# A change to a kernel

A Trainium2 kernel in Tile. Each change is traced through the code before it is run; then its result is given, and at the end why.

## The inputs

From the reference program:

~~~python
kernel_name = 'mk_hybrid_d1_jaxref_r8_02cb15'
~~~

The reference program's inputs, by name, type and shape:

~~~text
L0_attn_a_x: float32 [2, 1024, 256]
L0_attn_a_w_qkv: float32 [256, 288]
L0_attn_a_b_qkv: float32 [288]
L0_attn_a_w_fc: float32 [256, 256]
L0_attn_a_b_fc: float32 [256]
L0_attn_b_Wq: float32 [256, 256]
L0_attn_b_Wk: float32 [256, 256]
L0_attn_b_Wv: float32 [256, 256]
L0_attn_b_Wo: float32 [256, 256]
L0_ffn_w12: float32 [8, 256, 256]
L0_ffn_w3: float32 [8, 256, 128]
L0_ffn_router_w: float32 [8, 256]
L0_ffn_expert_bias: float32 [8]
L0_ffn_sw1: float32 [1024, 256]
L0_ffn_sw2: float32 [1024, 256]
L0_ffn_sw3: float32 [256, 1024]
~~~

## The kernel

This version passes the check below. Parts that the changes do not touch are left out, as marked.

~~~python
from collections import deque
from contextlib import ExitStack
from functools import partial
import numpy as np
import concourse.bass as bass
import concourse.tile as tile
from concourse import mybir
from concourse.masks import make_identity
from concourse._compat import with_exitstack
F32 = mybir.dt.float32
I32 = mybir.dt.int32
AF = mybir.ActivationFunctionType
ALU = mybir.AluOpType
AX = mybir.AxisListType
P = 128
BATCH, SEQ, E = 2, 1024, 256
H, D = 16, 16
NG = 4
TB = 512
# ... lines 20 to 26 stand in the diff
ENGINES = {
    mybir.EngineType.PE,
    mybir.EngineType.DVE,
    mybir.EngineType.Activation,
    mybir.EngineType.Pool,
    mybir.EngineType.SP,
}
SLOPES = [0.5 ** (h * 8.0 / H) for h in range(1, H + 1)]
@with_exitstack
def tile_block(ctx: ExitStack, tc: tile.TileContext, a: dict, out: bass.AP):
    nc = tc.nc
    const = ctx.enter_context(tc.tile_pool(name="const", bufs=1))
    lnp = ctx.enter_context(tc.tile_pool(name="ln", bufs=3))
    ap = ctx.enter_context(tc.tile_pool(name="attn", bufs=2))
    dp = ctx.enter_context(tc.tile_pool(name="attn_dr", bufs=2, space=bass.MemoryType.DRAM))
    fp = ctx.enter_context(tc.tile_pool(name="ffn", bufs=2))
    pool = ctx.enter_context(tc.tile_pool(name="psum", bufs=1, space=bass.MemoryType.PSUM))
    xs = []
    for tb in range(NTB):
        t = const.tile([P, TB // P, E], F32, tag=f"x{tb}", name=f"x{tb}")
        nc.sync.dma_start(t, a["x"][tb * TB : (tb + 1) * TB, :].rearrange("(t p) d -> p t d", p=P))
        xs.append(t)
# ... lines 49 to 54 left out
    def attention_weights(s, eng):
        w = {}
        for n in ("wk", "wv"):
            src = a[f"{s}_{n}"]
            w[n] = load(f"{s}_{n}", [P, src.shape[0] // P, src.shape[1]], rows(src), eng)
        w["bias"] = load(f"{s}_bias", list(a[f"{s}_bias"].shape), a[f"{s}_bias"], eng)
        return w
    def load_over(w, n, eng):
        src = a[f"{'ab'[w]}_{n}"]
        t = const.tile([P, src.shape[0] // P, src.shape[1]], F32, tag=n, name=f"{'ab'[w]}_{n}")
# ... lines 65 to 72 left out
    w_r = load("router", [P, EC, NX], rows(a["router"]), nc.gpsimd)
    e_bias = load("ebias", [P, NX], a["ebias"].partition_broadcast(P), nc.gpsimd)
# ... lines 75 to 78 left out
    hidden_keys = const.tile([P, TB], F32, tag="hidden", name="hidden")
    nc.gpsimd.memset(hidden_keys, 0.0)
    nc.gpsimd.affine_select(
        out=hidden_keys[:, TB - P : TB],
        in_=hidden_keys[:, TB - P : TB],
        compare_op=ALU.is_ge,
        fill=NEG,
# ... lines 86 to 89 left out
    later_keys = const.tile([P, P], F32, tag="later", name="later")
    nc.gpsimd.memset(later_keys, 0.0)
    nc.gpsimd.affine_select(
        out=later_keys,
        in_=later_keys,
        compare_op=ALU.is_ge,
        fill=NEG,
        base=0,
        pattern=[[1, P]],
        channel_multiplier=-1,
    )
    lower = const.tile([P, NX, NX], F32, tag="lower", name="lower")
    nc.gpsimd.memset(lower, 1.0)
    nc.gpsimd.affine_select(
        out=lower, in_=lower, compare_op=ALU.is_gt, fill=0.0, base=0, pattern=[[1, NX], [-1, NX]], channel_multiplier=0
    )
    before = const.tile([P, P], F32, tag="before", name="before")
    nc.gpsimd.memset(before, 1.0)
    nc.gpsimd.affine_select(
        out=before, in_=before, compare_op=ALU.is_gt, fill=0.0, base=0, pattern=[[1, P]], channel_multiplier=-1
# ... lines 110 to 115 stand in the diff
    nc.gpsimd.iota(row_at, pattern=[[0, 1]], base=0, channel_multiplier=1, allow_small_or_imprecise_dtypes=True)
    sorted_x = [dp.tile([NT * P, E], F32, tag=f"sx{i}", name=f"sx{i}", bufs=1) for i in range(2)]
    sorted_y = [dp.tile([NT * P, E], F32, tag=f"sy{i}", name=f"sy{i}", bufs=1) for i in range(2)]
    zeros = hidden_keys[:, 0:E]
    for t in sorted_x:
        nc.gpsimd.dma_start(t.rearrange("(j p) d -> p j d", p=P), zeros.unsqueeze(1).broadcast_to([P, NT, E]))
    nc.gpsimd.tensor_scalar(w_3, w_3, 0.5, None, ALU.mult)
    ps = [pool.tile([P, 2, 512], F32, tag=f"ps{i}", name=f"ps{i}") for i in range(4)]
    pairs, halves = deque(range(4)), []
    def one():
        if not halves:
            n, _ = two()
            halves.extend([(n, 0), (n, 1)])
        n, j = halves.pop(0)
        return (n, j), ps[n][:, j, :]
    def free_one(at):
        halves.insert(0, at)
        n = at[0]
        if (n, 0) in halves and (n, 1) in halves:
            halves.remove((n, 0))
            halves.remove((n, 1))
            pairs.append(n)
    turns_of = [0] * 4
    def two():
        n = pairs.popleft()
        turns_of[n] += 1
        return n, ps[n]
    def alone(at, ins):
        n, j = at
        own = ins.ins.engine
        key = f"bank{n}_{turns_of[n]}_"
        tc.add_to_no_dep_group(f"{key}{j}_{own}", ins.ins)
        for e in (mybir.EngineType.PE, mybir.EngineType.DVE, mybir.EngineType.Activation):
            if e != own:
# ... lines 150 to 156 stand in the diff
        later.append([steps, f])
    def chain(*steps):
        def add(i):
# ... lines 160 to 166 stand in the diff
        add(0)
    def layernorm_pieces(s, tb, xh):
        x = xs[tb]
        nt = TB // P
        st = lnp.tile([P, nt, 6], F32, tag="st", name=f"st{s}_{tb}")
        mv = lnp.tile([P, nt, 2], F32, tag="mv", name=f"mv{s}_{tb}")
        rstd = lnp.tile([P, nt], F32, tag="rstd", name=f"rstd{s}_{tb}")
        def stats(t):
            nc.vector.bn_stats(st[:, t, :], x[:, t, :])
            nc.vector.bn_aggr(mv[:, t, :], st[:, t, :])
        ve = lnp.tile([P, nt], F32, tag="ve", name=f"ve{s}_{tb}")
        tmp = lnp.tile([P, nt], F32, tag="tmp", name=f"tmp{s}_{tb}")
        def guess():
            nc.vector.tensor_scalar(ve, mv[:, :, 1], 1e-5, None, ALU.add)
            nc.vector.tensor_scalar(rstd.bitcast(I32), ve.bitcast(I32), 1, None, ALU.arith_shift_right)
            nc.vector.tensor_scalar(
                rstd.bitcast(I32), rstd.bitcast(I32), -1.0, float(0x5F3759DF), ALU.mult, ALU.add
            )
        def newton():
            nc.vector.scalar_tensor_tensor(tmp, ve, -0.5, rstd, ALU.mult, ALU.mult)
            nc.vector.tensor_tensor(tmp, tmp, rstd, ALU.mult)
            nc.vector.scalar_tensor_tensor(rstd, tmp, 1.5, rstd, ALU.add, ALU.mult)
        def apply(t):
            h = lnp.tile([P, E], F32, tag=f"xh{s % 2}", name=f"xh{s}_{tb}_{t}", bufs=8 if s % 2 else 4)
# ... lines 191 to 193 left out
            xh.append(h)
        r = [(0.55, partial(stats, t)) for t in range(nt)] + [(0.5, guess)] + [(0.5, newton)] * 3
        return r + [(0.25, partial(apply, t)) for t in range(nt)]
    xts, xhs, turning = {}, {}, []
    def turn(s, tb, c, xh):
        if c == 0:
            xts[s, tb] = lnp.tile([P, EC, TB], F32, tag=f"xt{s % 2}", name=f"xt{s}_{tb}", bufs=1 + s % 2)
        xt = xts[s, tb]
        n, pt = one()
        for t in range(TB // P):
            alone(n, nc.tensor.transpose(pt[:, t * P : (t + 1) * P], xh[t][:, c * P : (c + 1) * P], ident))
        if c == 0:
            alone(n, nc.vector.tensor_copy(xt[:, c, :], pt))
        else:
            alone(n, nc.scalar.copy(xt[:, c, :], pt))
        free_one(n)
    def normalize(s, tb, then):
        xh = xhs[s, tb] = []
# ... lines 212 to 218 stand in the diff
    LAG = 10
    units = [(w, tb, g4) for w in range(2) for tb in range(NTB) for g4 in range(NG)]
    qs, ks, vs, maxima = {}, {}, {}, {}
    def multi_query(w):
        return w == 0
    def key_tile(w, tb, g4):
        return ks[w, tb, 0 if multi_query(w) else g4]
    def queries(w, tb, g4):
        n, pq = one()
        for c in range(EC):
            alone(n, nc.tensor.matmul(
                pq,
                ws[w]["wq"][:, c, g4 * P : (g4 + 1) * P],
                xts[2 * w, tb][:, c, :],
                start=(c == 0),
                stop=(c == EC - 1),
            ))
        at = g4 if multi_query(w) else g4 * 2 + tb % 2
        q = ap.tile([P, TB], F32, tag="q", name=f"q{w}{tb}{g4}", bufs=5)
        qs[w, tb, g4] = q
        alone(n, nc.scalar.activation(q, pq, AF.Identity, bias=ws[w]["bias"][:, at : at + 1], scale=D**-0.5))
        free_one(n)
    def keys(w, tb, g4):
        n, pk = one()
        for c in range(EC):
            alone(n, nc.tensor.matmul(
# ... lines 245 to 250 left out
        k = ap.tile([P, TB], F32, tag="k", name=f"k{w}{tb}{g4}", bufs=8)
        ks[w, tb, g4] = k
        nb = ws[w]["bias"].shape[1]
        alone(n, nc.scalar.activation(k, pk, AF.Identity, bias=ws[w]["bias"][:, nb - 1 : nb]))
        free_one(n)
        if not multi_query(w):
            cols = slice(tb % 2 * TB, (tb % 2 + 1) * TB)
            for j, r in enumerate((R_LO, R_HI)):
                nc.gpsimd.dma_start(k[r:P:32, :], a["ramp"][j, cols].partition_broadcast(4))
    def values(w, tb, k0, vb, nh):
        nk = TB // P
        if k0 == 0:
            v = ap.tile([P, nk, nh, D + 1], F32, tag=f"v{w}", name=f"v{w}{tb}", bufs=3)
# ... lines 264 to 268 left out
        for i in range(vb):
            kt = k0 + i
            for c in range(EC):
                alone(n, nc.tensor.matmul(
# ... lines 273 to 278 left out
        if multi_query(w):
            alone(n, nc.vector.tensor_tensor(
                v[:, :, 0, 0:D], pv[:, :, 0, :], bv.unsqueeze(1).broadcast_to([P, nk, D]), ALU.add
            ))
        else:
            alone(n, nc.vector.tensor_copy(v[:, k0 : k0 + vb, :, 0:D], pv))
        free_one(n)
    def pieces(w, tb, g4):
        r = [partial(queries, w, tb, g4)]
        if not multi_query(w) or g4 == 0:
            r.append(partial(keys, w, tb, g4))
        if g4 == 0:
            nh = 1 if multi_query(w) else H
            vb = min(TB // P, TB // (nh * D))
            r += [partial(values, w, tb, k0, vb, nh) for k0 in range(0, TB // P, vb)]
# ... lines 294 to 300 left out
    def max_scores(n, t, ck, pr):
        w, tb, g4 = units[n]
        if t == ck == pr == 0:
            maxima[n] = (
                ap.tile([P, NG, TB // P], F32, tag="nm", name=f"nm{n}", bufs=3),
                ap.tile([P, NG, TB // P], F32, tag="mx", name=f"mx{n}", bufs=3),
            )
        wd = (t + 1) * P if ck == tb % 2 else TB
        return heads(pr, qs[w, tb, g4], t * P, key_tile(w, tb - tb % 2 + ck, g4), 0, wd)
    def max_read(n, t, ck, pr, ns, pair):
        w, tb, g4 = units[n]
        nm, mx = maxima[n]
        if ck == tb % 2:
            wd = (t + 1) * P
            for j in range(2):
                h = 2 * pr + j
                junk = ap.tile([P, TB], F32, tag="junk", name=f"junk{n}_{t}_{h}", bufs=1)
                nc.vector.tensor_tensor_reduce(
                    junk[:, 0:wd],
                    pair[:, j, 0:wd],
                    hidden_keys[:, TB - wd : TB],
                    -1.0,
                    -NEG,
                    ALU.add,
                    ALU.min,
                    nm[:, h, t : t + 1],
                )
# ... lines 328 to 336 stand in the diff
        row = ap.tile([NG * 4, P], F32, tag="row", name=f"row{n}", bufs=1)
        alone(bank, nc.scalar.copy(row, pm))
        free_one(bank)
        nc.sync.dma_start(qs[w, tb, g4][R_SHIFT:P:32, :].rearrange("p (t i) -> p t i", i=P), row)
    def first_query(n, kb):
        return max(0, kb - 4 * (units[n][1] % 2)) * P
    def exp_scores(n, kb, pr):
        w, tb, g4 = units[n]
        k = key_tile(w, tb - tb % 2 + kb // 4, g4)
        return heads(pr, k, kb % 4 * P, qs[w, tb, g4], first_query(n, kb), TB)
    def exp_read(n, kb, pr, ns, pair, e):
        w, tb, g4 = units[n]
        c0 = first_query(n, kb)
        diagonal = kb >= 4 * (tb % 2)
        for j in range(2):
            if diagonal and not multi_query(w) and SLOPES[g4 * 4 + 2 * pr + j] * P > 80:
                blk = pair[:, j, c0 : c0 + P]
                nc.vector.tensor_tensor(blk, blk, later_keys, ALU.add)
        nc.scalar.activation(e[:, 2 * pr : 2 * pr + 2, c0:TB], pair[:, :, c0:TB], AF.Exp)
        pairs.append(ns)
        if diagonal:
            blk = e[:, 2 * pr : 2 * pr + 2, c0 : c0 + P]
            nc.gpsimd.affine_select(
# ... lines 360 to 362 left out
                fill=0.0,
# ... lines 364 to 368 left out
    def weigh(n, k0, es):
        w, tb, g4 = units[n]
        v = vs[w, tb - tb % 2 + k0 // 4]
        bank, av = one()
        for i, e in enumerate(es):
            c0 = first_query(n, k0 + i)
            for g in range(4):
                alone(bank, nc.tensor.matmul(
                    av[g * 32 : g * 32 + D + 1, c0:TB],
                    v[:, i, 0 if multi_query(w) else g4 * 4 + g, :],
                    e[:, g, c0:TB],
# ... lines 380 to 382 left out
        if k0 == 0:
            u = ap.tile([P, TB], F32, tag="u", name=f"u{n}", bufs=2)
            alone(bank, nc.scalar.copy(u, av))
            parts[n] = u
        else:
            u = parts[n]
            alone(bank, nc.vector.tensor_tensor(u, u, av, ALU.add))
        free_one(bank)
        if k0 == 4 * (tb % 2):
            gather(n, parts.pop(n))
    outs, done = {}, {}
    def gather(n, u):
        w, tb, g4 = units[n]
        if g4 % 2 == 0:
            outs[w, tb] = (
                ap.tile([P, TB], F32, tag="uc", name=f"uc{n}", bufs=3),
                ap.tile([P, TB], F32, tag="rb", name=f"rb{n}", bufs=2),
            )
        uc, rb = outs[w, tb]
        den = ap.tile([P, 16], F32, tag="den", name=f"den{n}", bufs=2)
# ... lines 403 to 407 left out
        after(2, partial(divide, n, den, uc, rb))
    def divide(n, den, uc, rb):
        w, tb, g4 = units[n]
        nc.vector.reciprocal(den, den)
        row = dp.tile([4, TB], F32, tag="dr", name=f"dr{n}", bufs=2)
# ... lines 413 to 416 left out
        if g4 % 2 == 1:
            after(2, partial(multiply, n, uc, rb))
    def multiply(n, uc, rb):
        w, tb, g4 = units[n]
        nc.gpsimd.tensor_tensor(uc, uc, rb, ALU.mult)
        done.setdefault((w, tb), []).append(uc)
        if g4 == NG - 1:
            for t in range(0, TB // P, 2):
                queue.append(partial(project, w, tb, t))
            queue.append(partial(start_ffn, w, tb))
            if (w, tb) == (0, NTB - 1):
                queue.append(partial(load_over, 1, "wo", nc.sync))
    def project(w, tb, t0):
        n, po = one()
        po = po.rearrange("p (k d) -> p k d", k=2)
        for k in range(2):
            for g in range(2):
                alone(n, nc.tensor.matmul(
                    po[:, k, :],
                    done[w, tb][g][:, (t0 + k) * P : (t0 + k + 1) * P],
                    ws[w]["wo"][:, g, :],
                    start=(g == 0),
                    stop=(g == 1),
                ))
# ... lines 441 to 456 stand in the diff
        def small(x, shape):
            return fp.tile(shape, F32, tag=x, name=f"{x}{n}", bufs=1)
        sg, sel, rank, top = (small(x, [P, nt, NX]) for x in ("sg", "sel", "rank", "top"))
        tot = small("tot", [P, nt])
        full = [P, nt, NX, NX]
        gt, eq = small("gt", full), small("eq", full)
        other = sel.unsqueeze(2).broadcast_to(full)
        own = sel.unsqueeze(3).broadcast_to(full)
        def scores():
            bank, pr = one()
            pr = pr[:, 0 : nt * NX].rearrange("p (t e) -> p t e", e=NX)
            for t in range(nt):
                for c in range(EC):
                    mm = nc.tensor.matmul(
                        pr[:, t, :], xt[:, c, t * P : (t + 1) * P], w_r[:, c, :], start=(c == 0), stop=(c == EC - 1)
                    )
                    alone(bank, mm)
            alone(bank, nc.scalar.activation(sg, pr, AF.Tanh, scale=0.5))
            free_one(bank)
        def selection():
            nc.vector.tensor_scalar(sg, sg, 0.5, 0.5, ALU.mult, ALU.add)
            nc.vector.tensor_tensor(sel, sg, e_bias.unsqueeze(1).broadcast_to([P, nt, NX]), ALU.add)
# ... lines 479 to 482 left out
        def equal_before():
            nc.vector.tensor_tensor(eq, eq, lower.unsqueeze(1).broadcast_to(full), ALU.mult)
        def ranks():
            nc.vector.tensor_tensor(gt, gt, eq, ALU.add)
            nc.vector.tensor_reduce(rank, gt, AX.X, ALU.add)
        def best():
            nc.vector.tensor_scalar(m0, rank, 0.5, None, ALU.is_lt)
            nc.vector.tensor_scalar(m1, rank, 1.0, None, ALU.is_equal)
            nc.vector.scalar_tensor_tensor(top, rank, 1.5, sg, ALU.is_lt, ALU.mult)
        def shares():
            nc.vector.tensor_reduce(tot, top, AX.X, ALU.add)
            nc.vector.tensor_scalar(tot, tot, 1e-9, None, ALU.add)
            nc.vector.reciprocal(tot, tot)
            nc.vector.scalar_tensor_tensor(
                cw, top, 0.5, tot.unsqueeze(2).broadcast_to([P, nt, NX]), ALU.mult, ALU.mult
            )
        def chosen():
            then()
            vector.append((0.7, shares))
        v = [(selection, 0.35), (better, 0.45), (equal, 0.45), (equal_before, 0.45), (ranks, 0.9), (best, 0.55)]
        chain((queue, scores), *[(vector, x, us) for x, us in v], (vector, chosen, 0.0))
    counts = [const.tile([P, 2 - i, 4 + SEQ // P, NX], F32, tag=f"counts{i}", name=f"counts{i}") for i in range(2)]
# ... lines 505 to 511 stand in the diff
        both, at = small("both", [P, nt, NX]), small("at", [P, nt, NX])
        tiles, first, end = (small(x, [P, NX]) for x in ("tiles", "first", "end"))
        tiles_i = end.bitcast(I32)
        part = small("part", [P, NX, NX])
        mine = small("gt", [P, 2, nt, NX])
        row = small("row", [P, 2, nt])
        past, expert = small("eq", [P, NT, NX]), small("expert", [P, NT])
        pos = fp.tile([P, 2, nt], I32, tag="pos", name=f"pos{f}", bufs=2)
        share = fp.tile([P, 2, nt], F32, tag="share", name=f"share{f}", bufs=2)
        wrow = fp.tile([P, NT], I32, tag="wrow", name=f"wrow{f}", bufs=2)
        placed[f] = pos, share, wrow
        a0, a1 = counts
        def either():
            nc.vector.tensor_tensor(both, picked[:, 0, :, :], picked[:, 1, :, :], ALU.add)
        def counting():
            bank, pc = one()
            pc = pc[:, 0 : 2 * nt * NX]
            for k, lhs in enumerate((ones, before)):
                mm = nc.tensor.matmul(
                    pc[:, k * nt * NX : (k + 1) * nt * NX],
                    lhs,
                    both.rearrange("p t e -> p (t e)"),
                    start=True,
# ... lines 535 to 552 stand in the diff
            nc.vector.scalar_tensor_tensor(
                at, first.unsqueeze(1).broadcast_to([P, nt, NX]), float(P), at, ALU.mult, ALU.add
            )
        def pick(what, to):
            nc.vector.tensor_tensor(mine, picked, what.unsqueeze(1).broadcast_to([P, 2, nt, NX]), ALU.mult)
            nc.vector.tensor_reduce(to, mine, AX.X, ALU.add)
# ... lines 559 to 570 stand in the diff
        def weights():
# ... lines 572 to 578 stand in the diff
    def by_row(ap):
# ... lines 580 to 592 stand in the diff
    def load_block(i):
        if i < len(blocks):
            w = fp.tile([P, EC, 2 * P], F32, tag="w12", name=f"w{i}", bufs=3)
            nc.sync.dma_start(w, a["w12"][i % NS])
            loaded[i] = w
    hs = {}
    def gate(i):
        ln, tb, c = blocks[i]
        load_block(i + 2)
        bank, pg = one()
        for k in range(EC):
            mm = nc.tensor.matmul(pg, loaded[i][:, k, 0:P], xts[ln, tb][:, k, :], start=(k == 0), stop=(k == EC - 1))
            alone(bank, mm)
        h = fp.tile([P, TB], F32, tag="h", name=f"h{i}", bufs=5)
        alone(bank, nc.scalar.activation(h, pg, AF.Tanh, scale=0.5))
        alone(bank, nc.vector.scalar_tensor_tensor(h, h, 1.0, pg, ALU.add, ALU.mult))
        free_one(bank)
        hs[i] = h
    def linear(i):
        ln, tb, c = blocks[i]
        w = loaded.pop(i)
        bank, pl = one()
        for k in range(EC):
            mm = nc.tensor.matmul(pl, w[:, k, P : 2 * P], xts[ln, tb][:, k, :], start=(k == 0), stop=(k == EC - 1))
            alone(bank, mm)
        alone(bank, nc.vector.tensor_tensor(hs[i], hs[i], pl, ALU.mult))
        free_one(bank)
    def shared_out(i0, t0):
        ln, tb, c0 = blocks[i0]
        bank, po = one()
        po = po.rearrange("p (k d) -> p k d", k=2)
        for k in range(2):
            cols = slice((t0 + k) * P, (t0 + k + 1) * P)
            for i in range(4):
                alone(bank, nc.tensor.matmul(po[:, k, :], hs[i0 + i][:, cols], w_3[:, c0 + i, :], start=(i == 0), stop=(i == 3)))
        x = xs[tb][:, t0 : t0 + 2, :]
# ... lines 629 to 644 stand in the diff
            nc.sync.dma_start(
                xr[:, 0:n, :], sorted_x[f % 2][j0 : j0 + n * P, :].rearrange("(k p) d -> p k d", p=P)
# ... lines 647 to 656 stand in the diff
            for c in range(EC):
                alone(bank, nc.tensor.transpose(pt[:, c, k, :], xr[:, k, c * P : (c + 1) * P], ident))
        xt = fp.tile([P, EC, 2, P], F32, tag="xst", name=f"xst{f}_{g}", bufs=2)
        alone(bank, nc.vector.tensor_copy(xt[:, :, 0:n, :], pt[:, :, 0:n, :]))
        free_one(bank)
# ... lines 662 to 671 stand in the diff
                    cols = slice(c * E + j * P, c * E + (j + 1) * P)
                    mm = nc.tensor.matmul(
                        gu[:, j, k, :], w[:, cols], xt[:, c, k, :], start=(c == 0), stop=(c == EC - 1)
                    )
                    alone(bank, mm)
        h = fp.tile([P, 2, P], F32, tag="ht", name=f"ht{f}_{g}", bufs=2)
        alone(bank, nc.scalar.activation(h[:, 0:n, :], gu[:, 0, 0:n, :], AF.Tanh, scale=0.5))
        alone(
            bank,
            nc.vector.scalar_tensor_tensor(h[:, 0:n, :], h[:, 0:n, :], 1.0, gu[:, 0, 0:n, :], ALU.add, ALU.mult),
        )
        alone(bank, nc.vector.tensor_tensor(h[:, 0:n, :], h[:, 0:n, :], gu[:, 1, 0:n, :], ALU.mult))
        free_one(bank)
# ... lines 685 to 694 stand in the diff
        alone(bank, nc.scalar.copy(y[:, 0:n, :], py[:, 0:n, :]))
        free_one(bank)
        j0 = 2 * g * P
        nc.sync.dma_start(
            sorted_y[f % 2][j0 : j0 + n * P, :].rearrange("(k p) d -> p k d", p=P), y[:, 0:n, :]
        )
    def collect(f, t):
# ... lines 702 to 717 stand in the diff
        if done_parts[ln, tb] == 2:
            if ln == 1:
                normalize(2, tb, partial(ready.add, (1, tb)))
# ... lines 721 to 732 stand in the diff
    def next_ffn():
# ... lines 734 to 740 stand in the diff
        i0 = ((ln // 2) * NTB + tb) * NS
        r, late = [], []
        for c in range(c0, c0 + 4):
            r += [(1.7, partial(gate, i0 + c)), (1.7, partial(linear, i0 + c))]
        return r, [(3.4, partial(shared_out, i0 + c0, t)) for t in range(0, TB // P, 2)]
    def shared_end(ln, tb):
# ... lines 747 to 794 stand in the diff
    max_steps, exp_steps = [], []
    for n, (w, tb, g4) in enumerate(units):
        max_steps += [(n, t, ck) for t in range(TB // P) for ck in range(tb % 2 + 1)]
        exp_steps += [(n, kb) for kb in range(4 * (tb % 2) + 4)]
    def prepare(n):
        queue.extend(pieces(*units[n]))
# ... lines 801 to 808 stand in the diff
        load_block(1)
        normalize(0, 0, partial(added_bias, 0))
        while vector:
            vector.popleft()[1]()
        asked, normed = 0, 1
        ending, es = None, []
# ... lines 815 to 821 stand in the diff
                im += 1
            lag = im - ix > LAG or im == total or not m
            if ix < im and lag and ended.get(exp_steps[ix][0], i) <= i - 2:
                x = exp_steps[ix]
                ix += 1
            got = [(max_scores(*m, half) if m else None, exp_scores(*x, 1 - half) if x else None) for half in range(2)]
            if x:
                es.append(ap.tile([P, 4, TB], F32, tag="e", name=f"e{ix}", bufs=4))
            for half in range(2):
                if x:
# ... lines 832 to 875 stand in the diff
            for y in later:
                y[0] -= 1
            i += 1
        assert not es and len(pairs) == 4
def _heads_cols(w):
    r = np.zeros((w.shape[0], H, 32), np.float32)
    r[:, :, :D] = w.reshape(w.shape[0], H, D)
    return r.reshape(w.shape[0], H * 32)
def _arrays(i):
    i = {k: np.asarray(v) for k, v in i.items()}
    a = {}
    a["x"] = i["L0_attn_a_x"].reshape(BATCH * SEQ, E)
    w, bias = i["L0_attn_a_w_qkv"], i["L0_attn_a_b_qkv"]
    a["a_wq"] = _heads_cols(w[:, :E])
    wk = np.zeros((E, 4, 32), np.float32)
# ... lines 891 to 900 left out
    key = one.copy()
# ... lines 902 to 912 left out
    pos = np.arange(SEQ)
    a["ramp"] = np.stack([pos - TB // 2, pos - TB - TB // 2]).astype(np.float32)
# ... lines 915 to 921 left out
    w = gated(i["L0_ffn_w12"][:, :HR], i["L0_ffn_w12"][:, HR:]).reshape(NX, P, 2 * E)
    a["w_e"] = np.concatenate([w, i["L0_ffn_w3"].transpose(0, 2, 1)], 2).reshape(NX * P, 3 * E)
    return {k: np.ascontiguousarray(v) for k, v in a.items()}
def kernel(**inputs):
    import concourse.bacc as bacc
    from concourse.bass_utils import run_bass_kernel_spmd
# ... lines 928 to 932 left out
    out = nc.dram_tensor("out_0_dram", (BATCH * SEQ, E), F32, kind="ExternalOutput").ap()
# ... lines 934 to 936 left out
    return r.results[0]["out_0_dram"].reshape(BATCH, SEQ, E)
~~~

## The check

Each version is built for the chip and then run in the instruction-level simulator with its race detector on. The run must end, and the outputs must be finite and agree with the reference within bounds. A version can fail by a data race, a semaphore race, a deadlock, NaN or inf, wrong values, a read of memory that it has not written, or a refusal by the build. The simulator fills memory that was never written with NaN and refuses most reads of bytes that still belong to an earlier tile. Tile gives a tile its slot at its first write; tiles of one tag take their slots in the order in which the code first writes them, while other ready work may be reordered; a deadlock over slots is found when the kernel is built.

## Change 1, to the kernel above

~~~diff
--- before.py
+++ after.py
@@ -20,7 +20,8 @@
 NTB = BATCH * SEQ // TB
 NX, HS, HR = 8, 1024, 128
 NS = HS // 128
-NT = 2 * SEQ // 128 + NX - 1
+SORTED = [(1, (0,)), (1, (1,)), (1, (2,)), (1, (3,)), (3, (0, 1)), (3, (2,)), (3, (3,))]
+TILES = [2 * len(tbs) * TB // 128 + NX - 1 for _, tbs in SORTED]
 EC = E // P
 NEG = -1e30
 R_SHIFT, R_LO, R_HI = 16, 17, 18
@@ -110,6 +111,7 @@
     )
     ones = const.tile([P, P], F32, tag="ones", name="ones")
     nc.gpsimd.memset(ones, 1.0)
+    NT = max(TILES)
     tile_at = const.tile([P, NT], F32, tag="tile_at", name="tile_at")
     nc.gpsimd.iota(tile_at, pattern=[[1, NT]], base=0, channel_multiplier=0, allow_small_or_imprecise_dtypes=True)
     row_at = const.tile([P, 1], F32, tag="row_at", name="row_at")
@@ -150,7 +152,7 @@
                 tc.declare_no_dep(ins.ins, group=f"{key}{1 - j}_{e}", reason="another bank of the pair")
     vector = deque()
     queue = deque()
-    fill = deque()
+    fill, routed_fill = deque(), deque()
     moves = deque()
     later = []
     def after(steps, f):
@@ -160,7 +162,12 @@
             if i < len(steps):
                 q, f, *us = steps[i]
                 f = partial(run, i, f)
-                q.append((us[0], f) if us else f)
+                if us:
+                    q.append((us[0], f))
+                elif i:
+                    after(0, partial(q.append, f))
+                else:
+                    q.append(f)
         def run(i, f):
             f()
             add(i + 1)
@@ -212,7 +219,7 @@
         def turns():
             todo = [partial(turn, s, tb, c, xh) for c in range(EC)] + [then]
             if s % 2:
-                queue.extend(todo)
+                after(0, partial(queue.extend, todo))
             else:
                 turning.append(((s // 2, tb, 0), todo))
         vector.extend(layernorm_pieces(s, tb, xh) + [(0.0, turns)])
@@ -328,9 +335,13 @@
         else:
             nc.vector.tensor_reduce(mx[:, 2 * pr : 2 * pr + 2, t], pair, AX.X, ALU.max, negate=True)
         pairs.append(ns)
-    def max_end(n):
+    def max_join(n):
+        nm, mx = maxima[n]
+        if units[n][1] % 2 == 1:
+            nc.vector.tensor_tensor(nm, nm, mx, ALU.min)
+    def max_turn(n):
         w, tb, g4 = units[n]
-        nm, mx = maxima.pop(n)
+        nm, _ = maxima.pop(n)
         bank, pm = one()
         pm = pm[0 : NG * 4, 0:P]
         alone(bank, nc.tensor.transpose(pm, nm.rearrange("p h t -> p (h t)"), ident))
@@ -441,16 +452,22 @@
         x = xs[tb][:, t0 : t0 + 2, :]
         alone(n, nc.vector.tensor_tensor(x, x, po, ALU.add))
         free_one(n)
-    picks, placed, scattered = {}, {}, set()
+    picks, placed, scattered, collected = {}, {}, set(), set()
+    def sorting(ln, tb):
+        return next(f for f, (l, tbs) in enumerate(SORTED) if l == ln and tb in tbs)
+    def token_tile(f, t):
+        return SORTED[f][1][t * P // TB], t % (TB // P)
     def routing(ln, tb, then):
         xt = xts[ln, tb]
         nt = TB // P
         n = f"{ln}_{tb}"
-        f, t0 = (ln // 2) * BATCH + tb // 2, tb % 2 * nt
+        f = sorting(ln, tb)
+        tbs = SORTED[f][1]
+        t0 = tbs.index(tb) * nt
         if t0 == 0:
             picks[f] = (
-                fp.tile([P, 2, 2 * nt, NX], F32, tag="picked", name=f"picked{f}", bufs=1),
-                fp.tile([P, 2 * nt, NX], F32, tag="cw", name=f"cw{f}", bufs=1),
+                fp.tile([P, 2, len(tbs) * nt, NX], F32, tag="picked", name=f"picked{f}", bufs=1),
+                fp.tile([P, len(tbs) * nt, NX], F32, tag="cw", name=f"cw{f}", bufs=1),
             )
         m0, m1 = (picks[f][0][:, k, t0 : t0 + nt, :] for k in range(2))
         cw = picks[f][1][:, t0 : t0 + nt, :]
@@ -505,7 +522,7 @@
     for t in counts:
         nc.gpsimd.memset(t, 0.0)
     def places(f):
-        nt = SEQ // P
+        nt, NT = len(SORTED[f][1]) * TB // P, TILES[f]
         picked, cw = picks.pop(f)
         def small(x, shape):
             return fp.tile(shape, F32, tag=x, name=f"{x}{f}", bufs=1)
@@ -535,18 +552,18 @@
                     stop=True,
                 )
                 alone(bank, mm)
-            alone(bank, nc.scalar.copy(a0[:, :, 4:, :], pc.rearrange("p (k t e) -> p k t e", k=2, e=NX)))
+            alone(bank, nc.scalar.copy(a0[:, :, 4 : 4 + nt, :], pc.rearrange("p (k t e) -> p k t e", k=2, e=NX)))
             free_one(bank)
         def along():
             x, y = a0[:, 0, :, :], a1[:, 0, :, :]
-            nc.vector.tensor_tensor(y[:, 4:, :], x[:, 4:, :], x[:, 3:-1, :], ALU.add)
-            nc.vector.tensor_tensor(x[:, 4:, :], y[:, 4:, :], y[:, 2:-2, :], ALU.add)
-            nc.vector.tensor_tensor(y[:, 4:, :], x[:, 4:, :], x[:, 0:-4, :], ALU.add)
+            for d in (1, 2, 4):
+                nc.vector.tensor_tensor(y[:, 4 : 4 + nt, :], x[:, 4 : 4 + nt, :], x[:, 4 - d : 4 - d + nt, :], ALU.add)
+                x, y = y, x
         def tiling():
             nc.vector.tensor_scalar(tiles_i, a1[:, 0, 3 + nt, :], float(P - 1), None, ALU.add)
             nc.vector.tensor_scalar(tiles_i, tiles_i, 7, None, ALU.arith_shift_right)
             nc.vector.tensor_copy(tiles, tiles_i)
-            nc.vector.tensor_tensor(at, a1[:, 0, 3 : 3 + nt, :], a0[:, 1, 4:, :], ALU.add)
+            nc.vector.tensor_tensor(at, a1[:, 0, 3 : 3 + nt, :], a0[:, 1, 4 : 4 + nt, :], ALU.add)
         def starts():
             nc.vector.tensor_tensor(part, lower, tiles.unsqueeze(1).broadcast_to([P, NX, NX]), ALU.mult)
             nc.vector.tensor_reduce(first, part, AX.X, ALU.add)
@@ -559,12 +576,12 @@
         def rows_known():
             nc.vector.tensor_copy(pos, row)
             for t in range(nt):
-                moves.append(partial(scatter, f, t))
+                moves.append((2, partial(scatter, f, t)))
         def passed():
             nc.vector.tensor_tensor(end, first, tiles, ALU.add)
             nc.vector.tensor_tensor(
                 past,
-                tile_at.unsqueeze(2).broadcast_to([P, NT, NX]),
+                tile_at[:, 0:NT].unsqueeze(2).broadcast_to([P, NT, NX]),
                 end.unsqueeze(1).broadcast_to([P, NT, NX]),
                 ALU.is_ge,
             )
@@ -572,7 +589,7 @@
             nc.vector.tensor_reduce(expert, past, AX.X, ALU.add)
             nc.vector.tensor_scalar(expert, expert, float(NX - 1), float(P), ALU.min, ALU.mult)
             nc.vector.tensor_scalar(wrow, expert, row_at[:, 0:1], None, ALU.add)
-            moves.append(partial(begin_routed, f))
+            moves.append((3, partial(begin_routed, f)))
         v = [(along, 0.65), (tiling, 0.7), (starts, 0.65), (partial(pick, at, row), 0.6), (rows_known, 0.2)]
         v += [(passed, 0.55), (weights, 0.6), (partial(pick, cw, share), 0.6)]
         chain((vector, either, 0.2), (queue, counting), *[(vector, x, us) for x, us in v])
@@ -580,13 +597,14 @@
         return bass.IndirectOffsetOnAxis(ap, 0)
     def scatter(f, t):
         pos = placed[f][0]
-        h = xhs[(f // BATCH) * 2 + 1, f % BATCH * 2 + t // 4][t % 4]
+        tb, i = token_tile(f, t)
+        h = xhs[SORTED[f][0], tb][i]
         for k in range(2):
             d = nc.gpsimd.indirect_dma_start(sorted_x[f % 2], by_row(pos[:, k, t : t + 1]), h, None)
             tc.declare_no_dep(d.ins, group=f"scatter{f}", reason="rows of one writer each")
             tc.add_to_no_dep_group(f"scatter{f}", d.ins)
             nc.gpsimd.nop()
-        if t == SEQ // P - 1:
+        if t == len(SORTED[f][1]) * TB // P - 1:
             scattered.add(f)
     blocks = [(ln, tb, c) for ln in (1, 3) for tb in range(NTB) for c in range(NS)]
     loaded = {}
@@ -629,16 +647,16 @@
         alone(bank, nc.vector.tensor_tensor(x, x, po, ALU.add))
         free_one(bank)
     turned, tile_w, tile_h = {}, {}, {}
-    def group(g):
-        return range(2 * g, min(2 * g + 2, NT))
+    def group(f, g):
+        return range(2 * g, min(2 * g + 2, TILES[f]))
     def fetch_weights(f, g):
         wrow = placed[f][2]
-        for j in group(g):
+        for j in group(f, g):
             w = fp.tile([P, 3 * E], F32, tag="wt", name=f"wt{f}_{j}", bufs=4)
             nc.gpsimd.indirect_dma_start(w, None, a["w_e"], by_row(wrow[:, j : j + 1]))
             tile_w[f, j] = w
     def fetch_tokens(f, g):
-        n = len(group(g))
+        n = len(group(f, g))
         if n:
             xr = fp.tile([P, 2, E], F32, tag="xr", name=f"xr{f}_{g}", bufs=2)
             j0 = 2 * g * P
@@ -647,10 +665,10 @@
             )
             turned[f, g] = xr
     def turn_tiles(f, g):
-        if 2 * g >= NT:
+        if 2 * g >= TILES[f]:
             return
         xr = turned[f, g]
-        n = len(group(g))
+        n = len(group(f, g))
         bank, pt = one()
         pt = pt.rearrange("p (c k i) -> p c k i", c=EC, k=2)
         for k in range(n):
@@ -662,10 +680,10 @@
         turned[f, g] = xt
     def hidden_tiles(f, g):
         xt = turned.pop((f, g))
-        n = len(group(g))
+        n = len(group(f, g))
         bank, gu = one()
         gu = gu.rearrange("p (j k i) -> p j k i", j=2, k=2)
-        for k, i in enumerate(group(g)):
+        for k, i in enumerate(group(f, g)):
             w = tile_w[f, i]
             for j in range(2):
                 for c in range(EC):
@@ -685,10 +703,10 @@
         tile_h[f, g] = h
     def out_tiles(f, g):
         h = tile_h.pop((f, g))
-        n = len(group(g))
+        n = len(group(f, g))
         bank, py = one()
         py = py.rearrange("p (k d) -> p k d", k=2)
-        for k, i in enumerate(group(g)):
+        for k, i in enumerate(group(f, g)):
             w = tile_w.pop((f, i))
             alone(bank, nc.tensor.matmul(py[:, k, :], h[:, k, :], w[:, 2 * E : 3 * E], start=True, stop=True))
         y = fp.tile([P, 2, E], F32, tag="yt", name=f"yt{f}_{g}", bufs=2)
@@ -702,16 +720,16 @@
         pos = placed[f][0]
         for k in range(2):
             y = fp.tile([P, E], F32, tag="yg", name=f"yg{f}_{t}_{k}", bufs=4)
-            nc.gpsimd.indirect_dma_start(y, None, sorted_y[f % 2], by_row(pos[:, k, t : t + 1]))
+            nc.gpsimd.indirect_dma_start(y, None, sorted_y[f % 2][0 : TILES[f] * P, :], by_row(pos[:, k, t : t + 1]))
             back[f, t, k] = y
     def combine(f, t):
         share = placed[f][1]
-        tb = f % BATCH * 2 + t // 4
-        x = xs[tb][:, t % 4, :]
+        tb, i = token_tile(f, t)
+        x = xs[tb][:, i, :]
         for k in range(2):
             nc.vector.scalar_tensor_tensor(x, back.pop((f, t, k)), share[:, k, t : t + 1], x, ALU.mult, ALU.add)
-        if t % 4 == 3:
-            part_done((f // BATCH) * 2 + 1, tb)
+        if i == TB // P - 1:
+            part_done(SORTED[f][0], tb)
     back, done_parts = {}, {}
     def part_done(ln, tb):
         done_parts[ln, tb] = done_parts.get((ln, tb), 0) + 1
@@ -721,12 +739,13 @@
             else:
                 nc.sync.dma_start(out[tb * TB : (tb + 1) * TB, :].rearrange("(t p) d -> p t d", p=P), xs[tb])
     def collect_all(f):
-        nt = SEQ // P
+        nt = len(SORTED[f][1]) * TB // P
         for t in range(nt):
-            moves.append(partial(collect, f, t))
+            moves.append((2, partial(collect, f, t)))
             if t:
-                moves.append(partial(combine, f, t - 1))
-        moves.append(partial(combine, f, nt - 1))
+                moves.append((0, partial(combine, f, t - 1)))
+        moves.append((0, partial(combine, f, nt - 1)))
+        moves.append((0, partial(collected.add, f)))
     ready, waiting, shared_done = set(), [], set()
     def start_ffn(w, tb):
         waiting.append((2 * w + 1, tb))
@@ -734,7 +753,8 @@
         if waiting:
             ln, tb = waiting[0]
             n = (ln // 2) * NTB + tb
-            if n < 2 or (n - 2 in shared_done and n // 2 - 1 in scattered and not rest):
+            f = sorting(ln, tb)
+            if not sorting_now and (n < 2 or n - 2 in shared_done) and (f < 2 or f - 2 in collected):
                 waiting.pop(0)
                 normalize(ln, tb, partial(ffn, ln, tb))
     def shared_pieces(ln, tb, c0):
@@ -747,48 +767,48 @@
         shared_done.add((ln // 2) * NTB + tb)
         part_done(ln, tb)
     def ffn(ln, tb):
-        f = (ln // 2) * BATCH + tb // 2
-        if tb % 2 == 0:
-            routing(ln, tb, lambda: None)
-        else:
-            routing(ln, tb, partial(places, f))
+        f = sorting(ln, tb)
+        last = tb == SORTED[f][1][-1]
+        routing(ln, tb, partial(places, f) if last else lambda: None)
         h0, y0 = shared_pieces(ln, tb, 0)
         h1, y1 = shared_pieces(ln, tb, 4)
         y1.append((0.0, partial(shared_end, ln, tb)))
-        if tb % 2 == 0:
-            fill.extend(h0 + h1[:2] + y0 + h1[2:] + y1)
-        elif f < 2 * BATCH - 1:
-            fill.extend(h0 + h1[:2] + y0 + h1[2:] + y1)
-            rest[f] = deque()
-        else:
-            fill.extend(h0 + h1[:2] + y0)
-            rest[f] = deque(h1[2:] + y1)
-    rest = {}
+        fill.extend(h0 + h1[:2] + y0 + h1[2:] + y1)
+        if last:
+            sorting_now.add(f)
+    sorting_now, turned_all = set(), set()
     def begin_routed(f):
+        if f and f - 1 not in turned_all:
+            after(0, partial(begin_routed, f))
+            return
         for g in range(2):
             fetch_weights(f, g)
+        after(1, partial(begin_tokens, f))
+    def begin_tokens(f):
+        for g in range(2):
             fetch_tokens(f, g)
-        after(3, partial(routed, f, rest.pop(f)))
-    def routed(f, between):
-        def hide(g):
-            turn_tiles(f, g + 1)
-            fetch_tokens(f, g + 2)
-            hidden_tiles(f, g)
-        def both(g):
-            if g:
-                put(g - 1)
-            hide(g)
-        def put(g):
-            out_tiles(f, g)
-            fetch_weights(f, g + 2)
-        fill.append((0.5, partial(turn_tiles, f, 0)))
-        for g in range((NT + 1) // 2):
-            fill.append((3.0, partial(both, g)))
-            if between:
-                fill.append(between.popleft())
-        fill.append((0.9, partial(put, (NT + 1) // 2 - 1)))
-        fill.extend(between)
-        fill.append((0.0, partial(after, 2, partial(collect_all, f))))
+        sorting_now.remove(f)
+        after(2, partial(routed, f))
+    def routed(f):
+        ng = (TILES[f] + 1) // 2
+        def step(g):
+            if g > 0:
+                out_tiles(f, g - 1)
+                fetch_weights(f, g + 1)
+            if g < ng:
+                turn_tiles(f, g + 1)
+                fetch_tokens(f, g + 2)
+                hidden_tiles(f, g)
+        routed_fill.append((0.5, partial(turn_tiles, f, 0)))
+        for g in range(ng + 1):
+            routed_fill.append((3.0 if g < ng else 0.9, partial(step, g)))
+        routed_fill.append((0.0, partial(turned_all.add, f)))
+        routed_fill.append((0.0, partial(after, 0, partial(collect_all, f))))
+    turn_of = [0]
+    def fill_piece():
+        turn_of[0] += 1
+        q = (fill, routed_fill)[turn_of[0] % 2]
+        return (q or fill or routed_fill).popleft()
     def added_bias(tb):
         nc.gpsimd.tensor_tensor(xs[tb], xs[tb], bo.unsqueeze(1).broadcast_to([P, TB // P, E]), ALU.add)
         ready.add((0, tb))
@@ -801,8 +821,9 @@
         if units[n] == (0, NTB - 1, NG - 1):
             queue.append(partial(load_over, 1, "wq", nc.sync))
         queue.append(partial(prepared.add, n))
-    RATE = 1.6
+    RATE, SPREAD = 2.0, 16
     VECTOR = 0.8
+    MOVES = 3
     prepared, ended = set(), {}
     with tc.manual_schedule(engines=ENGINES):
         load_block(0)
@@ -815,7 +836,7 @@
         im = ix = i = 0
         credit = spare = 0.0
         total = len(max_steps)
-        while ix < total or later or queue or vector or fill or waiting or moves:
+        while ix < total or later or queue or vector or fill or routed_fill or waiting or moves:
             m = x = None
             if im < total and max_steps[im][0] in prepared:
                 m = max_steps[im]
@@ -832,44 +853,47 @@
                     exp_read(*x, 1 - half, *got[half][1], es[-1])
                 if m:
                     max_read(*m, half, *got[half][0])
-            if m and units[m[0]][1] % 2 and (im == total or max_steps[im][0] != m[0]):
-                nc.vector.tensor_tensor(*maxima[m[0]][:1], *maxima[m[0]], ALU.min)
+            unit_ends = m and (im == total or max_steps[im][0] != m[0])
+            if unit_ends:
+                max_join(m[0])
+            cur = max_steps[im - 1][0] if im else -1
+            busy = 1 if m or x else 4
             for half in range(2):
                 if turning and asked < len(units) and turning[0][0] == units[asked]:
                     queue.extend(turning.pop(0)[1])
-                cur = max_steps[im - 1][0] if im else -1
                 if asked < len(units) and asked <= cur + 1 and units[asked][:2] in ready:
                     prepare(asked)
                     asked += 1
                 if normed < NTB and cur >= 0 and units[cur][:2] == (0, normed - 1):
                     normalize(0, normed, partial(added_bias, normed))
                     normed += 1
-                for _ in range(1 if m or x else 4):
-                    spare = min(spare + VECTOR, 2 * VECTOR)
-                    while vector and spare > 0:
-                        us, f = vector.popleft()
-                        f()
-                        spare -= us
+                spare = min(spare + busy * VECTOR, 2 * busy * VECTOR)
+                while vector and spare > 0:
+                    us, f = vector.popleft()
+                    f()
+                    spare -= us
+                for _ in range(busy):
                     if queue:
                         queue.popleft()()
-                for _ in range(2 if m or x else 8):
-                    if moves:
-                        moves.popleft()()
-                credit = min(credit + RATE, 2 * RATE)
-                while fill and credit > 0:
-                    cost, f = fill.popleft()
-                    f()
-                    credit -= cost
-                if half == 1 and ending is not None:
-                    max_end(ending)
-                    ended[ending] = i
-                    ending = None
                 next_ffn()
+            room = busy * MOVES
+            while moves and room > 0:
+                n, f = moves.popleft()
+                f()
+                room -= n
+            rate = min(max(sum(us for us, _ in [*fill, *routed_fill]) / SPREAD, RATE), 2 * RATE)
+            credit = min(credit + rate, 2 * rate)
+            while (fill or routed_fill) and credit > 0:
+                us, f = fill_piece()
+                f()
+                credit -= us
+            if ending is not None:
+                max_turn(ending)
+                ended[ending] = i
+            ending = m[0] if unit_ends else None
             if x and x[1] % 4 == 3:
                 weigh(x[0], x[1] - 3, es)
                 es = []
-            if m and (im == total or max_steps[im][0] != m[0]):
-                ending = m[0]
             for y in [y for y in later if y[0] <= 0]:
                 later.remove(y)
                 y[1]()
~~~

### Trace

1. Hunks in order.
- Constants: `SORTED` has seven sortings and `TILES` replaces module `NT`.
- `tile_block`: local `NT = max(TILES)` sizes `tile_at`, `sorted_x` and `sorted_y`.
- `routed_fill` is new. `chain` and `turns` defer some queue pushes by `after(0, ...)`.
- `max_end` becomes `max_turn`, and the main loop's `ALU.min` moves into `max_join` (tags `nm`, `mx`, `row`).
- `routing` and `places`: `picked` and `cw` sizes, `counts` slices.
- `scatter`, `combine`: map f,t to a token block. The gather source is sliced.
- `group(f, g)`; `next_ffn` gate; `ffn`; `begin_routed`, `begin_tokens`, `routed`.
- Main loop: rates, costed moves, order of `max_turn`.

2. Sizes. One block gives 2*1*512/128 + 7 = 15 tiles; two blocks give 2*2*4 + 7 = 23. So TILES = [15,15,15,15,23,15,15] and `NT` = 23, which equals the old 2*1024/128 + 7. DRAM and `tile_at` do not grow. In `places`, `nt, NT = ...` makes a local, and `passed` reads `tile_at[:, 0:NT]`, which fits [P, NT, NX].

3. Prefix sums. Columns 0..3 of `counts` are zero from the memset. For nt=4: d=1 writes a1[4:8] from a0[4:8] and a0[3:7]; d=2 writes a0[4:8] from a1[4:8] and a1[2:6]; d=4 writes a1[4:8] from a0[4:8] and a0[0:4], all pad. The total is a1[...,3+nt] = column 7, the exclusive prefix is a1[3:7]. For nt=8 (f=4), d=4 reads a0[0:8], and the total is column 11 of 12. `a0[:, 1, 4:4+nt]` holds the within-tile ranks, untouched by the loop. Does nt=4 after nt=8 (f=5) read stale columns? The reads end at column 7, all rewritten. Correct.

4. Token mapping. f=4, t=5: tbs (0,1)[5*128//512 = 1] = 1, and i=1. `combine` calls `part_done` at i=3, so at t=3 for tb 0 and t=7 for tb 1. `picks[4]` is made at t0=0 and filled at 0:4 and 4:8; `places(4)` comes only with tb=1, as `last` says. f=2: `tbs.index(2)` = 0. Good.

5. Are unwritten DRAM bytes read? For f=0, `sorted_y[0][0 : 15*128, :]` is read. Groups 0..7 write tiles 0,1,...,14, group 7 having one. At f=4, 23 tiles need groups 0..11, all run by `range(ng + 1)` with ng=12. `sorted_x` was fully zeroed, so rows no scatter reached hold zeros or older finite rows, and `pos` never selects their outputs.

6. Group loop, ng=8. Fetched first: weights 0,1 (four `wt`), tokens 0,1 (two `xr`). `turn_tiles(0)`. step(0): turn 1, fetch tokens 2 into the slot of xr0, already turned; hidden 0. step(1): out 0 pops two `wt`, then weights 2; turn 2 takes the slot of `xst` 0, read by hidden 0. step(7): out 6, weights 8 empty, turn 8 returns at 16 >= 15, tokens 9 has n=0 and allocates nothing, hidden 7. step(8): out 7, and `fetch_weights(f, 9)` is empty. No slot is demanded before its last reader is written.

7. Can sorting f+1 overlap f in `wt` or `xr`? `if f and f - 1 not in turned_all` re-posts `begin_routed`; `turned_all.add` sits behind step(ng). The re-post in `later` becomes -1 after the decrement and runs next iteration; the snapshot list prevents an endless inner loop. `fill_piece` falls through to whichever queue is nonempty, guarded by `fill or routed_fill`.

8. Reuse of f%2 buffers and of `pos`, `share`, `wrow` (bufs=2). `next_ffn` needs `f - 2 in collected`, and `collected.add` follows the last `combine` in `moves`. f=2 can thus write `pos` only after f=0 has been read. `fetch_tokens` follows all scatters of its f, because `rows_known` posts them to FIFO `moves` before `weights` posts `begin_routed`. These DMAs touch DRAM tiles whose dependencies Tile tracks; only scatters of one f are excused from one another, and their rows are distinct.

9. The bufs=1 tiles `picked`, `cw`, `sg`, `sel`. `sorting_now` is set only in `ffn`, a few trips after `normalize`. Can a second normalize slip in and interleave two routings? Attention of an even tb takes 4*4 = 16 trips, of an odd tb 32, so `start_ffn` calls come at least about 16 trips apart. A layernorm costs 5.2 us against 1.6 us a trip, with three turns at 2 a trip: about 6 to 8 trips. After `begin_tokens` clears the flag, `pick(cw)` is already in FIFO `vector`, ahead of a new layernorm. Backlog could narrow the gap. `n - 2 in shared_done` makes a release wait for the shared work of the block two before it, about 41 us of fill at 2 to 4 us a trip, at least 10 trips. Closed by estimate, not by a guard.

10. Tag `xh0` (bufs=4), even s. `normalize(2, tb)` now fires earlier, since f=0 no longer waits for tb 1. Could its applies precede the turn of (0,3), or its entry sit ahead in `turning` and block `units[asked]`? (0,3) is normalized when cur reaches unit 8, trip about 52, and turned when asked is 12, about 61. f=0: ffn near 45, sorted near 57, `routed` near 61, 25 us at 2 a trip gives 75, combined near 78. (2,0) follows (0,3) by about 17 trips, and turns from about 84 when asked is 16.

11. (2,1) after (2,0)'s turn: ffn(1,1) near 77, so combine near 112; safe. (2,2) near 130, after (2,1) turned near 115. (2,2) is turned when asked is 24, near 140; (2,3) needs f=3, whose ffn is near 125, so near 157. Order holds with about 15 trips to spare. If attention stalls, the loop waits for `ready`, which these same steps supply.

12. Tag `xh1` (bufs=8). f=4 keeps (3,0) and (3,1), eight tiles. (3,2) needs `not sorting_now`, cleared in `begin_tokens(4)` after the scatters, and shared_done 4. Its `start_ffn` comes 16 trips after (3,1)'s, more than the 8 needed to set the flag. `xt1` has two slots and the `n - 2 in shared_done` gate.

13. `max_join` runs in the unit's last trip after both halves of `max_read`; `max_turn` one trip later, popping `maxima`. `ending` takes m[0] only after the old one is handled. `ended` = i, and exp starts at i+2, so the shift DMA is written earlier in code. `one()` there finds a bank, since each piece frees its own.

14. `moves`: collect0, collect1, combine0, collect2... keeps at most four `yg`. `room` starts positive each trip, so it always progresses. h tag: 4 gates plus one before y0 is five of five. `load_block` order is FIFO in `fill`.

15. PSUM: `pc` is 64 or 128 columns in one bank; the copy's 4-D view matches `a0[:, :, 4 : 4 + nt, :]`. No operand moves to an illegal memory or engine.

16. Weighing. Arithmetic, slices and buffer gates hold. The riskiest new access is the earlier `xh0` write of `normalize(2, 0)`, which would deadlock if ahead of (0,3)'s turn; the trip count places it after. The riskiest read, `sorted_y`, is closed by the slice `[0 : TILES[f] * P, :]`. The forecast is a pass, with slot deadlock as the residual risk.

Verdict before the run: it passes the check (chance of passing: 77 in 100).

### Result

The version passed the check. It also gave the right result on a Trainium2 chip.

## Why change 1 passed

A near version deadlocked:

~~~text
DeadlockException: Deadlock detected!
Tile wt3_22_8873 (needed by I-8876, InstDMACopy from kernel.py::651) is waiting for a slot of tag 'wt' of pool 'ffn' (bufs=4); all of that tag's slots are held by wt4_0_8848, wt4_1_8852, wt4_2_8858, wt4_3_8862.
If the tiles on a line above must be live at the same time, raise bufs= for their tag or give some of them another tag.
  line 948, in kernel: with tile.TileContext(nc) as tc:
~~~

From that version to this one (the hunks that bear on the fault; 9 others are left out):

~~~diff
--- before.py
+++ after.py
@@ -21,5 +21,5 @@
 NX, HS, HR = 8, 1024, 128
 NS = HS // 128
-SORTED = [(1, (0,)), (1, (1,)), (1, (2, 3)), (3, (0, 1)), (3, (2,)), (3, (3,))]
+SORTED = [(1, (0,)), (1, (1,)), (1, (2,)), (1, (3,)), (3, (0, 1)), (3, (2,)), (3, (3,))]
 TILES = [2 * len(tbs) * TB // 128 + NX - 1 for _, tbs in SORTED]
 EC = E // P
@@ -750,5 +755,5 @@
             n = (ln // 2) * NTB + tb
             f = sorting(ln, tb)
-            if not rest and (n < 2 or n - 2 in shared_done) and (f < 2 or f - 2 in collected):
+            if not sorting_now and (n < 2 or n - 2 in shared_done) and (f < 2 or f - 2 in collected):
                 waiting.pop(0)
                 normalize(ln, tb, partial(ffn, ln, tb))
@@ -769,18 +774,21 @@
         h1, y1 = shared_pieces(ln, tb, 4)
         y1.append((0.0, partial(shared_end, ln, tb)))
-        if f < len(SORTED) - 1:
-            fill.extend(h0 + h1[:2] + y0 + h1[2:] + y1)
-            if last:
-                rest[f] = deque()
-        else:
-            fill.extend(h0 + h1[:2] + y0)
-            rest[f] = deque(h1[2:] + y1)
-    rest = {}
+        fill.extend(h0 + h1[:2] + y0 + h1[2:] + y1)
+        if last:
+            sorting_now.add(f)
+    sorting_now, turned_all = set(), set()
     def begin_routed(f):
+        if f and f - 1 not in turned_all:
+            after(0, partial(begin_routed, f))
+            return
         for g in range(2):
             fetch_weights(f, g)
+        after(1, partial(begin_tokens, f))
+    def begin_tokens(f):
+        for g in range(2):
             fetch_tokens(f, g)
-        after(3, partial(routed, f, rest.pop(f)))
-    def routed(f, between):
+        sorting_now.remove(f)
+        after(2, partial(routed, f))
+    def routed(f):
         ng = (TILES[f] + 1) // 2
         def step(g):
@@ -792,11 +800,14 @@
                 fetch_tokens(f, g + 2)
                 hidden_tiles(f, g)
-        fill.append((0.5, partial(turn_tiles, f, 0)))
+        routed_fill.append((0.5, partial(turn_tiles, f, 0)))
         for g in range(ng + 1):
-            fill.append((3.0 if g < ng else 0.9, partial(step, g)))
-            if between:
-                fill.append(between.popleft())
-        fill.extend(between)
-        fill.append((0.0, partial(after, 1, partial(collect_all, f))))
+            routed_fill.append((3.0 if g < ng else 0.9, partial(step, g)))
+        routed_fill.append((0.0, partial(turned_all.add, f)))
+        routed_fill.append((0.0, partial(after, 0, partial(collect_all, f))))
+    turn_of = [0]
+    def fill_piece():
+        turn_of[0] += 1
+        q = (fill, routed_fill)[turn_of[0] % 2]
+        return (q or fill or routed_fill).popleft()
     def added_bias(tb):
         nc.gpsimd.tensor_tensor(xs[tb], xs[tb], bo.unsqueeze(1).broadcast_to([P, TB // P, E]), ALU.add)
~~~

The tightest tag is `wt`, with four slots. A sorting fills them with groups 0 and 1, and each `step(g)` with `g > 0` pops one group in `out_tiles` before `fetch_weights(f, g + 1)` asks for another. If sorting f+1 takes slots before f has asked for its last tile, the order cannot be met: f+1's readers are written only after f's remaining work.

In the near version `begin_routed` ran straight from `moves`. Its gate in `next_ffn` watched `rest`, which `begin_routed` had popped, and `f - 2 in collected`; nothing asked whether the previous sorting had finished its tiles. Its sorting 3 is `(3, (0, 1))` with 23 tiles. `wt3_22` is its last tile, group 11, requested by `step(10)`. The message shows all four slots held by `wt4_0` to `wt4_3`, the opening fetches of sorting 4.

The passing version returns from `begin_routed` while `f - 1 not in turned_all`. `turned_all.add` stands in `routed_fill` behind the last `step`, so every `wt` of f is requested and read in code order before f+1 takes one. The rule, slots given in code order of first write, comes from the statement of Tile under "The check", and the message agrees with it. The fill queues also differ between the versions, and nine hunks are not printed; their separate effect was not run.

The trace in hindsight. The forecast was right. Step 7 decided it: it names `wt` and closes it with `f - 1 not in turned_all`, the line that the near version lacks. Step 9 is false in "three turns at 2 a trip": `EC` is 256/128 = 2, so there are two turns and then `then`. Step 16 put the main deadlock risk on `xh0`, while the near run broke on `wt`. Steps 9 to 12 rest on trip estimates, not on a guard alone; the pass settles their doubts about `small` tiles, `xh0` and `xh1` for this schedule only.

To carry over. When a change splits routed work into more sortings that share one tag, check that the next sorting's first fetches wait for the previous sorting's last request and read, not only for its start or for the sorting two back.
